# A change to a kernel

A Trainium2 kernel in raw Bass. Each change is traced through the code before it is run; then its result is given, and at the end why.

## The inputs

The reference program's inputs, by name, type and shape:

~~~text
L0_attn_a_x: float32 [4, 2048, 256]
L0_attn_a_Wq: float32 [256, 256]
L0_attn_a_Wk: float32 [256, 256]
L0_attn_a_Wv: float32 [256, 256]
L0_attn_a_Wo: float32 [256, 256]
L0_attn_b_Wq: float32 [256, 256]
L0_attn_b_bq: float32 [256]
L0_attn_b_Wk: float32 [256, 256]
L0_attn_b_bk: float32 [256]
L0_attn_b_Wv: float32 [256, 256]
L0_attn_b_bv: float32 [256]
L0_ffn_W_r: float32 [256, 256]
L0_ffn_W_k: float32 [256, 256]
L0_ffn_W_v: float32 [256, 256]
L0_ffn_mu_r: float32 [256]
L0_ffn_mu_k: float32 [256]
~~~

## The kernel

This version passes the check below. Parts that the changes do not touch are left out, as marked.

~~~python
from contextlib import ExitStack
import concourse.bass as bass
from concourse import mybir
F32 = mybir.dt.float32
BF16 = mybir.dt.bfloat16
ALU = mybir.AluOpType
ACT = mybir.ActivationFunctionType
AX = mybir.AxisListType
P = 128
B, T, C = 4, 2048, 256
H, D = 16, 16
CH = C // P
NK = 4
TC = T // NK
NJ = TC // P
G = 4
HG = H // G
VW = 32
# ... lines 19 to 24 stand in the diff
NPROD = len(Q_PART) * D
POS_STEP = 256
NPOS = T // POS_STEP * 3 + 3
FULL_ROWS = NPROD + NPOS + 3
BAND_ROWS = NPROD + 3
def start_at_one(eng, *semaphores):
    for s in semaphores:
        eng.sem_inc(s, 1)
def over_batches(eng, body):
    with eng.Fori(0, B - 1) as b:
        body(b, False)
    body(B - 1, True)
def project(nc, stage, consts, x, wq, wk, wv, bias, qk_parts, v_rows):
    with ExitStack() as ctx:
        def sb(name, shape, dt=F32):
            return ctx.enter_context(nc.sbuf_tensor(f"{stage}_{name}", shape, dt))
        def sem(name):
            return ctx.enter_context(nc.semaphore(f"{stage}_{name}"))
        def psum(name, shape):
# ... lines 44 to 53 left out
        held = sb("held", [P, 1])
# ... lines 55 to 131 left out
        def _(pool):
# ... lines 133 to 143 left out
            def norm(c, k):
                pool.wait_ge(aggr_done, c + 1)
                pool.tensor_tensor(vareps[:, k % 2], meanvar[:, k % 2, :, 1], eps[:], ALU.add).then_inc(vareps_done, 1)
# ... lines 147 to 169 left out
        def _(dve):
# ... lines 171 to 176 left out
            def norm(c, k, turn):
# ... lines 178 to 181 left out
                dve.memset(held[:], 0.0)
# ... lines 183 to 186 left out
                if not (isinstance(c, int) and c == 0):
# ... lines 188 to 195 left out
            def body(b, last):
                for k in range(NK):
# ... lines 198 to 200 left out
                    for i in range(4):
                        dve.wait_ge(qk_ready, 4 * c + i + 1)
                        dve.wait_ge(low_done, 1 + 4 * c)
                        dve.tensor_scalar(full[:, i], pQK[:, i], qk_bias[:, i // 2, i % 2:i % 2 + 1],
                                          0.25 if i < 2 else 1.0, ALU.add, ALU.mult).then_inc(full_done, 1)
                    for n in range(2):
# ... lines 207 to 209 left out
                        for j in range(2):
                            op = dve.tensor_tensor(
                                vst[:, k % 2, 2 * n + j, :, 0:D], pV[:, n, j].rearrange("p (h d) -> p h d", d=D),
                                v_bias[:].rearrange("p (h d) -> p h d", d=D), ALU.add)
                        op.then_inc(v_done, 1)
            over_batches(dve, body)
        @block.scalar
        def _(act):
            def copy_T(c, k):
                for h in range(CH):
                    act.wait_ge(xT_ready, 1 + 2 * c + h + 1)
                    if h == 0 and not (isinstance(c, int) and c == 0):
                        act.wait_ge(v_ready, 1 + 2 * (c - 1))
                    act.activation(xnT[:, k % 2, h], pT[:, h], ACT.Copy).then_inc(xnT_done, 1)
            copy_T(0, 0)
            def body(b, last):
                for k in range(NK):
                    c = b * NK + k
                    def high(i):
                        act.wait_ge(full_done, 1 + 4 * c + i + 1)
                        act.wait_ge(qk_stored[i], 1 + 16 * c)
                        act.activation(parts[:, i, 0], full[:, i], ACT.Copy).then_inc(high_done, 1)
                    def mid(i):
# ... lines 233 to 244 stand in the diff
            start_at_one(pe, xT_ready, v_ready)
            pe.wait_ge(w_loaded, 16 * n_w)
            def transpose(c, k):
                pe.wait_ge(xn_done, c + 1)
                pe.wait_ge(xnT_done, 2 * c)
                for h in range(CH):
                    for j in range(NJ):
                        last = pe.transpose(pT[:, h, j * P:(j + 1) * P], xn[:, k % 2, j, h * P:(h + 1) * P], ident[:])
                    last.then_inc(xT_ready, 1)
            transpose(0, 0)
            def body(b, last):
                for k in range(NK):
                    c = b * NK + k
                    pe.wait_ge(xnT_done, 2 * c + 2)
                    pe.wait_ge(full_done, 1 + 4 * c)
                    for i in range(4):
                        for h in range(CH):
                            mm = pe.matmul(pQK[:, i], w_sb[i // 2][:, h, i % 2 * P:(i % 2 + 1) * P],
                                           xnT[:, k % 2, h], start=(h == 0), stop=(h == CH - 1))
                        mm.then_inc(qk_ready, 1)
# ... lines 265 to 267 left out
                    for n in range(2):
                        for j in range(2):
                            t = 2 * n + j
                            for h in range(CH):
                                mm = pe.matmul(pV[:, n, j], xnT[:, k % 2, h, t * P:(t + 1) * P],
                                               w_sb[2][:, h], start=(h == 0), stop=(h == CH - 1))
                        mm.then_inc(v_ready, 1)
            over_batches(pe, body)
UNIT = [(q, t) for q in range(NK) for t in range(NJ * (q + 1))]
UNITS = len(UNIT)
CHUNK_ENDS = [NJ * (q + 1) * (q + 2) // 2 - 1 for q in range(NK)]
def unit_width(u):
    q, t = UNIT[u]
    return TC - max(0, t * P - q * TC)
def piece_width(i):
    h, t, s = PIECES[i]
    return min(TC, (t + 1) * P - s * TC)
def alternate(order):
    half = len(order) // 2
    return [i for pair in zip(order[half:][::-1], order[:half]) for i in pair]
def shares(unit_costs, piece_costs, by):
    whole, total, seen, done, out = sum(unit_costs[:by]), sum(piece_costs), 0, 0, []
    for u, cost in enumerate(unit_costs):
        seen += cost
        while done < len(piece_costs) and (sum(piece_costs[:done + 1]) <= total * seen / whole or u >= by - 1):
            done += 1
# ... lines 294 to 302 stand in the diff
def aux_count(n, q, flipped):
    return AUX * n + 1 + q + flipped
def attend_full(nc, stage, consts, qk_parts, v_rows, o_rows):
    with ExitStack() as ctx:
        def sb(name, shape, dt=F32):
            return ctx.enter_context(nc.sbuf_tensor(f"{stage}_{name}", shape, dt))
        def sem(name):
            return ctx.enter_context(nc.semaphore(f"{stage}_{name}"))
        def psum(name, shape):
            return ctx.enter_context(nc.psum_tensor(f"{stage}_{name}", shape, F32))
        q_op = [sb(f"q_op{g}", [FULL_ROWS, HG, T], BF16) for g in range(G)]
        k_op = [sb(f"k_op{g}", [FULL_ROWS, HG, T], BF16) for g in range(G)]
        v_sb = [sb(f"v_sb{i}", [P, TILES, HG, VW]) for i in range(2)]
        probs = sb("probs", [P, 2, HG, TC])
        ident = sb("ident", [P, P])
        identb = sb("identb", [P, P], BF16)
        mask_q = sb("mask_q", [P, P], BF16)
        mask_k = sb("mask_k", [P, P], BF16)
        maxes = sb("maxes", [P, HG, TILES, NK])
        negmax = sb("negmax", [P, P])
        max_rest = sb("max_rest", [HG * TILES, 2, P])
        max_parts = sb("max_parts", [HG * TILES, 3, P], BF16)
# ... lines 325 to 327 left out
        pS = psum("pS", [P, 2, 2, TC])
        pM = psum("pM", [P, 2, TC])
        pO = psum("pO", [P, TC])
        pX = psum("pX", [P, NJ, HG, VW])
        c_loaded = sem("c_loaded")
        qk_loaded = [sem(f"qk_loaded{g}") for g in range(G)]
        v_loaded = [sem(f"v_loaded{i}") for i in range(2)]
        max_loaded = sem("max_loaded")
        maxes_set = sem("maxes_set")
        s_ready = sem("s_ready")
        p_ready = sem("p_ready")
        p_used = sem("p_used")
        m_ready = sem("m_ready")
        m_used = sem("m_used")
        negmax_done = sem("negmax_done")
        split_step = sem("split_step")
        o_copied = sem("o_copied")
        aux_ready = sem("aux_ready")
        aux_free = sem("aux_free")
# ... lines 347 to 352 stand in the diff
            start_at_one(sp, o_stored)
            def load_qk(b, g):
                heads = slice(g * HG * D, (g + 1) * HG * D)
                for s in range(6):
                    for n, (dst, part) in enumerate(((q_op, Q_PART), (k_op, K_PART))):
                        sp.dma_start(dst[g][s * D:(s + 1) * D], qk_parts[n, b, part[s], heads].rearrange(
                            "(h d) t -> d h t", d=D)).then_inc(qk_loaded[g], 16)
                sp.dma_start(q_op[g][NPROD:NPROD + NPOS], consts["slopes"][g * HG:(g + 1) * HG].rearrange(
                    "h r t -> r h t")).then_inc(qk_loaded[g], 16)
            def load_v(b, g):
                sp.dma_start(v_sb[g % 2][:].rearrange("p t h d -> p t (h d)"),
                             v_rows[b, W:W + T, g * HG:(g + 1) * HG].rearrange("(t p) h d -> p t (h d)", p=P)
                             ).then_inc(v_loaded[g % 2], 16)
            for dst, name in ((ident, "ident"), (identb, "identb"), (mask_q, "mask_q"),
                              (mask_k, "mask_k")):
                sp.dma_start(dst[:], consts[name]).then_inc(c_loaded, 16)
            for g in range(G):
                for half in range(2):
                    sp.dma_start(k_op[g][NPROD:FULL_ROWS, 2 * half:2 * half + 2], consts["positions"].rearrange(
                        "r (a t) -> r a t", a=1).to_broadcast([NPOS + 3, 2, T])).then_inc(c_loaded, 16)
# ... lines 373 to 378 left out
            def store_max(n, g):
                sp.wait_ge(split_step, 4 * n + 4)
                for s in range(3):
                    row = FULL_ROWS - 3 + s
                    sp.dma_start(q_op[g][row:row + 1].rearrange("r h (t q) -> r (h t) q", q=P),
                                 max_parts[:, s]).then_inc(max_loaded, 16)
            store_max(0, 0)
            def body(b, last):
                for g in range(G):
                    n = b * G + g
                    for q in range(NK):
                        flipped = q == NK - 1 and not (last and g == G - 1)
                        if flipped:
                            store_max(n + 1, (g + 1) % G)
                        sp.wait_ge(aux_free, aux_count(n, q, flipped) + 1)
                        store_heads(sp, o_rows, o_norm, o_stored, b, g, q)
                    sp.wait_ge(p_used, UNITS * (n + 1) + 2)
                    if not last:
                        load_qk(b + 1, g)
                    if not (last and g >= 2):
                        load_v(b + (g + 2) // G, (g + 2) % G)
            over_batches(sp, body)
            sp.wait_ge(o_stored, 1 + 16 * B * G * NK)
# ... lines 402 to 423 stand in the diff
                pe.transpose(flat(pX)[:, 0:P], negmax[:], ident[:]).then_inc(aux_ready, 1)
            def turn_sums(n, q, flipped):
                pe.wait_ge(o_copied, 1 + NK * n + q + 1)
                pe.wait_ge(aux_free, aux_count(n, q, flipped))
                for j in range(NJ):
                    mm = pe.transpose(flat(pX)[:, j * P:(j + 1) * P], o_sb[:, j * P:(j + 1) * P], ident[:])
                mm.then_inc(aux_ready, 1)
            def scores(n, g, u, pair):
                q, t = UNIT[u]
                lo = max(0, t * P - q * TC)
                pe.wait_ge(p_ready, 2 * (UNITS * n + u) + pair + 1)
                for a in range(2):
                    h = 2 * pair + a
                    diag = t * P >= q * TC
                    mm = pe.matmul(pS[:, pair, a, lo:TC], k_op[g][:, h, t * P:(t + 1) * P],
                                   q_op[g][:, h, q * TC + lo:(q + 1) * TC], start=True, stop=not diag)
                    if diag:
                        mm = pe.matmul(pS[:, pair, a, lo:lo + P], identb[:], mask_k[:], start=False, stop=True)
                mm.then_inc(s_ready, 1)
            def values(n, g, u):
                q, t = UNIT[u]
                lo = max(0, t * P - q * TC)
                pe.wait_ge(p_ready, 2 * (UNITS * n + u + 1) + 2)
                if t == 0:
                    pe.wait_ge(o_copied, 1 + NK * n + q)
                for h in range(HG):
                    mm = pe.matmul(pO[VW * h:VW * (h + 1), lo:TC], v_sb[g % 2][:, t, h], probs[:, u % 2, h, lo:TC],
                                   start=(t == 0), stop=(u in CHUNK_ENDS))
# ... lines 452 to 458 stand in the diff
                    g, u = divmod(at, UNITS)
                    n = b * G + g
                    ahead = not (last and g == G - 1)
                    todo = []
                    if g < G:
                        if u == 0:
                            pe.wait_ge(max_loaded, 48 * (n + 1))
                            pe.wait_ge(v_loaded[g % 2], 16 * (b * 2 + g // 2 + 1))
                            if ahead:
                                pe.wait_ge(qk_loaded[(g + 1) % G], 16 * N_QK * (b + (g + 1) // G + 1))
                        todo = list(unit_pieces(u, PIECES_BY)) if ahead else []
                        cuts = [round(len(todo) * f) for f in (0, 0.2, 0.6)]
                        scores(n, g, u, 0)
                        for i in todo[cuts[0]:cuts[1]]:
                            piece(n + 1, (g + 1) % G, i)
                        scores(n, g, u, 1)
                        for i in todo[cuts[1]:cuts[2]]:
                            piece(n + 1, (g + 1) % G, i)
                        todo = todo[cuts[2]:]
                    if 1 <= at <= G * UNITS:
                        past, v = divmod(at - 1, UNITS)
                        values(b * G + past, past, v)
                    for i in todo:
                        piece(n + 1, (g + 1) % G, i)
                    if at >= 2 and (at - 2) % UNITS in CHUNK_ENDS:
                        past, v = divmod(at - 2, UNITS)
                        q = CHUNK_ENDS.index(v)
                        turn_sums(b * G + past, q, q == NK - 1 and not (last and past == G - 1))
                    if ahead and g < G and u == FLIP_AT:
                        flip_maxima(n + 1, aux_count(n, NK - 1, 0))
            over_batches(pe, body)
        @block.scalar
        def _(act):
            act.sem_inc(p_ready, 2)
            def body(b, last):
                for g in range(G):
                    n = b * G + g
                    for u in range(UNITS):
                        q, t = UNIT[u]
                        lo = max(0, t * P - q * TC)
                        act.wait_ge(p_used, UNITS * n + u + 1)
                        for pair in range(2):
                            act.wait_ge(s_ready, 2 * (UNITS * n + u) + pair + 1)
                            act.activation(probs[:, u % 2, 2 * pair:2 * pair + 2, lo:TC], pS[:, pair, :, lo:TC],
                                           ACT.Exp).then_inc(p_ready, 1)
            over_batches(act, body)
# ... lines 505 to 515 stand in the diff
                                  negate=True).then_inc(negmax_done, 1)
            def split_maxima(n, uses):
# ... lines 518 to 524 stand in the diff
                dve.wait_ge(p_used, UNITS * n + CHUNK_ENDS[q] + 1 + 2)
                dve.tensor_copy(o_sb[:], pO[:]).then_inc(o_copied, 1)
            def body(b, last):
                for at in range(G * UNITS + 2):
                    g, u = divmod(at, UNITS)
                    n = b * G + g
# ... lines 531 to 537 stand in the diff
                    if at >= 2 and (at - 2) % UNITS in CHUNK_ENDS:
                        past, v = divmod(at - 2, UNITS)
                        q = CHUNK_ENDS.index(v)
                        normalise(dve, b * G + past, q, q == NK - 1 and not (last and past == G - 1),
                                  pX, inv, o_norm, aux_ready, inv_done, o_stored, aux_free)
                    if ahead and u == MAX_AT:
                        finish_maxima(n + 1)
                    if ahead and u == FLIP_AT:
                        split_maxima(n + 1, aux_count(n, NK - 1, 0))
            over_batches(dve, body)
def flat(psum):
    return psum[:].rearrange("p j h d -> p (j h d)")
def normalise(dve, n, q, flipped, pX, inv, o_norm, aux_ready, inv_done, o_stored, aux_free):
    dve.wait_ge(aux_ready, aux_count(n, q, flipped) + 1)
    dve.reciprocal(inv[:], pX[:, :, :, D:D + 1]).then_inc(inv_done, 1)
    dve.wait_ge(inv_done, NK * n + q + 1)
    dve.wait_ge(o_stored, 1 + 16 * (NK * n + q))
    dve.tensor_tensor(o_norm[:], pX[:, :, :, 0:D], inv[:].to_broadcast([P, NJ, HG, D]), ALU.mult
                      ).then_inc(aux_free, 1)
def store_heads(sp, o_rows, o_norm, o_stored, b, g, q):
    sp.dma_start(o_rows[b, q * TC:(q + 1) * TC, g * HG * D:(g + 1) * HG * D].rearrange("(j p) c -> p j c", p=P),
                 o_norm[:].rearrange("p j h d -> p j (h d)")).then_inc(o_stored, 16)
def split_rows(dve, n, uses, pX, max_parts, max_rest, aux_ready, aux_free, max_loaded, split_step):
    flipped = flat(pX)[0:HG * TILES, 0:P]
    dve.wait_ge(aux_ready, uses + 1)
    dve.wait_ge(max_loaded, 48 * n)
    dve.tensor_copy(max_parts[:, 0], flipped).then_inc(split_step, 1)
    dve.wait_ge(split_step, 4 * n + 1)
    dve.tensor_tensor(max_rest[:, 0], flipped, max_parts[:, 0], ALU.subtract).then_inc(aux_free, 1)
    dve.wait_ge(aux_free, uses + 1)
    dve.tensor_copy(max_parts[:, 1], max_rest[:, 0]).then_inc(split_step, 1)
    dve.wait_ge(split_step, 4 * n + 2)
    dve.tensor_tensor(max_rest[:, 1], max_rest[:, 0], max_parts[:, 1], ALU.subtract).then_inc(split_step, 1)
    dve.wait_ge(split_step, 4 * n + 3)
# ... lines 572 to 578 stand in the diff
RING = 4
def attend_band(nc, stage, consts, qk_parts, v_rows, o_rows):
    with ExitStack() as ctx:
        def sb(name, shape, dt=F32):
            return ctx.enter_context(nc.sbuf_tensor(f"{stage}_{name}", shape, dt))
        def sem(name):
            return ctx.enter_context(nc.semaphore(f"{stage}_{name}"))
        def psum(name, shape):
            return ctx.enter_context(nc.psum_tensor(f"{stage}_{name}", shape, F32))
        q_op = [sb(f"q_op{g}", [BAND_ROWS, HG, T], BF16) for g in range(G)]
        k_op = [sb(f"k_op{g}", [BAND_ROWS, HG, W + T + W], BF16) for g in range(G)]
        v_sb = [sb(f"v_sb{i}", [P, KT, HG, VW]) for i in range(2)]
# ... lines 591 to 598 stand in the diff
        max_parts = sb("max_parts", [HG * TILES, 3, P], BF16)
        o_sb = sb("o_sb", [P, TC])
        inv = sb("inv", [P, NJ, HG, 1])
        o_norm = sb("o_norm", [P, NJ, HG, D])
        pS = psum("pS", [P, 2, HG, 2 * P])
        pM = psum("pM", [P, 2, 2, 2 * P])
        pO = psum("pO", [P, TC])
        pX = psum("pX", [P, NJ, HG, VW])
        c_loaded = sem("c_loaded")
        pads_set = sem("pads_set")
        qk_loaded = [sem(f"qk_loaded{g}") for g in range(G)]
        v_loaded = [sem(f"v_loaded{i}") for i in range(2)]
        max_loaded = sem("max_loaded")
        s_ready = sem("s_ready")
        p_ready = sem("p_ready")
        o_ready = sem("o_ready")
        m_ready = sem("m_ready")
        m_used = sem("m_used")
        negmax_done = sem("negmax_done")
        split_step = sem("split_step")
        o_copied = sem("o_copied")
        aux_ready = sem("aux_ready")
        aux_free = sem("aux_free")
# ... lines 622 to 627 stand in the diff
            start_at_one(sp, o_stored)
            def load_qk(b, g):
                heads = slice(g * HG * D, (g + 1) * HG * D)
                for s in range(6):
                    sp.dma_start(q_op[g][s * D:(s + 1) * D], qk_parts[0, b, Q_PART[s], heads].rearrange(
                        "(h d) t -> d h t", d=D)).then_inc(qk_loaded[g], 16)
                    sp.dma_start(k_op[g][s * D:(s + 1) * D, :, W:W + T], qk_parts[1, b, K_PART[s], heads].rearrange(
                        "(h d) t -> d h t", d=D)).then_inc(qk_loaded[g], 16)
            def load_v(b, g):
                sp.dma_start(v_sb[g % 2][:].rearrange("p t h d -> p t (h d)"),
                             v_rows[b, :, g * HG:(g + 1) * HG].rearrange("(t p) h d -> p t (h d)", p=P)
                             ).then_inc(v_loaded[g % 2], 16)
            for dst, name in ((ident, "ident"), (identb, "identb"), (mask_q, "band_q"),
                              (mask_k, "band_k")):
                sp.dma_start(dst[:], consts[name]).then_inc(c_loaded, 16)
            for g in range(G):
                sp.dma_start(k_op[g][NPROD:BAND_ROWS, :, W:W + T], consts["positions"][NPOS:NPOS + 3].rearrange(
                    "r (a t) -> r a t", a=1).to_broadcast([3, HG, T])).then_inc(c_loaded, 16)
            load_qk(0, 0)
# ... lines 647 to 651 left out
            def store_max(n, g):
                sp.wait_ge(split_step, 4 * n + 4)
                for s in range(3):
                    row = BAND_ROWS - 3 + s
                    sp.dma_start(q_op[g][row:row + 1].rearrange("r h (t q) -> r (h t) q", q=P),
                                 max_parts[:, s]).then_inc(max_loaded, 16)
            store_max(0, 0)
            def body(b, last):
                for g in range(G):
# ... lines 661 to 664 left out
                            store_max(n + 1, (g + 1) % G)
                        sp.wait_ge(aux_free, aux_count(n, q, flipped) + 1)
                        store_heads(sp, o_rows, o_norm, o_stored, b, g, q)
                    sp.wait_ge(o_ready, 1 + TILES * (n + 1))
                    if not last:
                        load_qk(b + 1, g)
                    if not (last and g >= 2):
                        load_v(b + (g + 2) // G, (g + 2) % G)
            over_batches(sp, body)
            sp.wait_ge(o_stored, 1 + 16 * B * G * NK)
        @block.gpsimd
        def _(pool):
            pool.memset(negmax[:, HG * TILES:], 0.0)
            for g in range(G):
                pool.memset(k_op[g][:, :, 0:W], 0.0)
                last = pool.memset(k_op[g][:, :, W + T:], 0.0)
            last.then_inc(pads_set, 1)
        @block.tensor
        def _(pe):
# ... lines 684 to 699 stand in the diff
                pe.transpose(flat(pX)[:, 0:P], negmax[:], ident[:]).then_inc(aux_ready, 1)
            def turn_sums(n, q, flipped):
                pe.wait_ge(o_copied, 1 + NK * n + q + 1)
                pe.wait_ge(aux_free, aux_count(n, q, flipped))
                for j in range(NJ):
                    mm = pe.transpose(flat(pX)[:, j * P:(j + 1) * P], o_sb[:, j * P:(j + 1) * P], ident[:])
                mm.then_inc(aux_ready, 1)
            def scores(n, g, j):
                lo, hi = (P if j == 0 else 0), (P if j == KT - 1 else 2 * P)
                edge = 0 if j == 0 else 2 if j == KT - 1 else 1
                pe.wait_ge(p_ready, KT * n + j + 1)
                for h in range(HG):
                    if h % 2 == 0:
                        pe.matmul(pS[:, (g * KT + j) % 2, h:h + 2, lo:hi], identb[:], mask_k[:, edge, :, lo:hi],
                                  start=True, stop=False)
                    mm = pe.matmul(pS[:, (g * KT + j) % 2, h, lo:hi], k_op[g][:, h, j * P:(j + 1) * P],
                                   q_op[g][:, h, (j - 1) * P + lo:(j - 1) * P + hi], start=False, stop=(h % 2 == 1))
                mm.then_inc(s_ready, 1)
            def values(n, g, t):
                pe.wait_ge(p_ready, KT * n + t + 2 + 2)
                if t % NJ == 0:
                    pe.wait_ge(o_copied, 1 + NK * n + t // NJ)
                for a in range(2):
                    for h in range(HG):
                        mm = pe.matmul(pO[VW * h:VW * (h + 1), t % NJ * P:(t % NJ + 1) * P], v_sb[g % 2][:, t + a, h],
                                       probs[:, (g * KT + t + a) % RING, h, P * (1 - a):P * (2 - a)],
                                       start=(a == 0), stop=(a == 1))
# ... lines 727 to 733 stand in the diff
                    g, j = divmod(at, KT)
                    n = b * G + g
                    ahead = g < G and not (last and g == G - 1)
                    if g < G:
                        if j == 0:
                            pe.wait_ge(max_loaded, 48 * (n + 1))
                            pe.wait_ge(v_loaded[g % 2], 16 * (b * 2 + g // 2 + 1))
                            if ahead:
                                pe.wait_ge(qk_loaded[(g + 1) % G], 16 * N_QK * (b + (g + 1) // G + 1))
                        scores(n, g, j)
                    todo = list(unit_pieces(j, BAND_PIECES_BY)) if ahead else []
                    for i in todo[:1]:
                        piece(n + 1, (g + 1) % G, i)
                    if at >= 2 and (at - 2) % KT < TILES:
                        past, t = divmod(at - 2, KT)
                        values(b * G + past, past, t)
                    for i in todo[1:]:
                        piece(n + 1, (g + 1) % G, i)
                    if at >= 3 and (at - 3) % KT in BAND_ENDS:
                        past, t = divmod(at - 3, KT)
                        q = BAND_ENDS.index(t)
                        turn_sums(b * G + past, q, q == NK - 1 and not (last and past == G - 1))
                    if ahead and j == BAND_FLIP_AT:
                        flip_maxima(n + 1, aux_count(n, NK - 1, 0))
            over_batches(pe, body)
        @block.scalar
        def _(act):
            act.sem_inc(p_ready, 2)
            def body(b, last):
                for at in range(G * KT):
                    g, j = divmod(at, KT)
                    n = b * G + g
                    lo, hi = (P if j == 0 else 0), (P if j == KT - 1 else 2 * P)
                    past, t = divmod(at - RING, KT)
                    done = TILES * past + min(t, TILES - 1) + 1 if at >= RING else 0
                    act.wait_ge(o_ready, 1 + b * (G * TILES) + done)
                    act.wait_ge(s_ready, KT * n + j + 1)
                    act.activation(probs[:, at % RING, :, lo:hi], pS[:, at % 2, :, lo:hi], ACT.Exp
                                   ).then_inc(p_ready, 1)
            over_batches(act, body)
# ... lines 774 to 791 stand in the diff
                dve.wait_ge(o_ready, 1 + TILES * n + NJ * (q + 1))
                dve.tensor_copy(o_sb[:], pO[:]).then_inc(o_copied, 1)
            def body(b, last):
                for at in range(G * KT + 2):
                    g, j = divmod(at, KT)
                    n = b * G + g
# ... lines 798 to 804 stand in the diff
                    if at >= 3 and (at - 3) % KT in BAND_ENDS:
                        past, t = divmod(at - 3, KT)
                        q = BAND_ENDS.index(t)
                        normalise(dve, b * G + past, q, q == NK - 1 and not (last and past == G - 1),
                                  pX, inv, o_norm, aux_ready, inv_done, o_stored, aux_free)
                    if ahead and j == BAND_MAX_AT:
                        finish_maxima(n + 1)
                    if ahead and j == BAND_FLIP_AT:
                        split_maxima(n + 1, aux_count(n, NK - 1, 0))
            over_batches(dve, body)
def mix(nc, stage, consts, x, o_rows, wo, wr, wk, wv, mu_r, mu_k, out):
    with ExitStack() as ctx:
        def sb(name, shape, dt=F32):
            return ctx.enter_context(nc.sbuf_tensor(f"{stage}_{name}", shape, dt))
        def sem(name):
            return ctx.enter_context(nc.semaphore(f"{stage}_{name}"))
        def psum(name, shape):
            return ctx.enter_context(nc.psum_tensor(f"{stage}_{name}", shape, F32))
        wr_sb, wk_sb, wv_sb = [sb(f"w{n}_sb", [P, CH, C]) for n in "rkv"]
# ... lines 824 to 833 left out
        held = sb("held", [P, 1])
# ... lines 835 to 916 left out
        def _(pool):
# ... lines 918 to 922 left out
            def norm(c, k):
                pool.wait_ge(aggr_done, c + 1)
                pool.tensor_tensor(vareps[:, k % 2], meanvar[:, k % 2, :, 1], eps[:], ALU.add).then_inc(vareps_done, 1)
                pool.wait_ge(vareps_done, c + 1)
                pool.tensor_tensor(rstd[:, k % 2], vareps[:, k % 2], power[:], ALU.pow).then_inc(rstd_done, 1)
            def differ(c, k):
# ... lines 929 to 931 left out
                pool.tensor_tensor(xnT[:, k % 2, :, 0:1], before, zero[:], ALU.add).then_inc(edge_done, 1)
# ... lines 933 to 938 left out
            def body(b, last):
                for k in range(NK):
# ... lines 941 to 949 left out
                    for n in range(2):
                        pool.wait_ge(prod_done, 1 + 2 * c + n + 1)
                        pool.tensor_tensor(x2[:, k % 2, 2 * n:2 * n + 2], x1[:, k, 2 * n:2 * n + 2], prod[:, n],
                                           ALU.add).then_inc(x2_done, 1)
            over_batches(pool, body)
        @block.vector
        def _(dve):
            start_at_one(dve, blend_done, prod_done)
            def residual(c, k, loads):
                dve.wait_ge(x_loaded[k % 2], 32 * loads)
                for n in range(2):
# ... lines 961 to 963 left out
                    if n == 0 and not (isinstance(c, int) and c < 3):
                        dve.wait_ge(x2_done, 1 + 2 * (c - 2))
                    op = dve.tensor_tensor(x1[:, k % NK, tiles], xt[:, k % 2, tiles],
                                           ot[:, k % 2, tiles] if wo is None else pA[:, n], ALU.add)
# ... lines 968 to 973 left out
                dve.memset(held[:], 0.0)
# ... lines 975 to 977 left out
            def normal(c, k):
                dve.wait_ge(rstd_done, c + 1)
                if not (isinstance(c, int) and c < 2):
# ... lines 981 to 985 left out
            def blend(c, k):
                dve.wait_ge(step_done, c + 1)
                for n, (dst, used) in enumerate(((xk, k_ready), (xr, r_ready))):
                    if not (isinstance(c, int) and c == 0):
                        dve.wait_ge(used, 1 + 2 * (c - 1))
                    for h in range(CH):
                        op = dve.scalar_tensor_tensor(
                            out=dst[:, k % 2, h], in0=step[:, h], scalar=mu[:, n, h:h + 1],
                            in1=xnT[:, k % 2, h, 0:TC], op0=ALU.mult, op1=ALU.add)
# ... lines 995 to 1052 left out
        def _(pe):
            start_at_one(pe, k_ready, r_ready, mv_ready)
            pe.wait_ge(w_loaded, 16 * N_W)
            def turn_heads(c, k, loads):
# ... lines 1057 to 1060 left out
                for h in range(CH):
                    for j in range(NJ):
                        mm = pe.transpose(pA[:, h].rearrange("p a c -> p (a c)")[:, j * P:(j + 1) * P],
                                          ot[:, k % 2, j, h * P:(h + 1) * P], ident[:])
                    mm.then_inc(oT_ready, 1)
            def project_heads(c):
# ... lines 1067 to 1069 left out
                for n in range(2):
                    for a in range(2):
                        t = 2 * n + a
                        for h in range(CH):
                            mm = pe.matmul(pA[:, n, a], oT[:, h, t * P:(t + 1) * P], wo_sb[:, h],
                                           start=(h == 0), stop=(h == CH - 1))
                    mm.then_inc(a_ready, 1)
            def transpose(c, k):
                pe.wait_ge(xn_done, c + 1)
                pe.wait_ge(xnT_done, 2 * c)
                for h in range(CH):
                    for j in range(NJ):
                        mm = pe.transpose(pT[:, h, j * P:(j + 1) * P], xn[:, k % 2, j, h * P:(h + 1) * P], ident[:])
                    mm.then_inc(xT_ready, 1)
            def rows_by(weights, lhs, dst, ready):
                for n in range(2):
                    for a in range(2):
                        t = 2 * n + a
                        for h in range(CH):
                            mm = pe.matmul(dst[:, n, a], lhs[:, h, t * P:(t + 1) * P], weights[:, h],
                                           start=(h == 0), stop=(h == CH - 1))
                    mm.then_inc(ready, 1)
# ... lines 1092 to 1095 left out
            def body(b, last):
                for k in range(NK):
# ... lines 1098 to 1102 left out
                    for m in range(CH):
                        for h in range(CH):
                            mm = pe.matmul(pKV[:, m].rearrange("p a c -> p (a c)"), wk_sb[:, h, m * P:(m + 1) * P],
                                           xk[:, k % 2, h], start=(h == 0), stop=(h == CH - 1))
                        mm.then_inc(k_ready, 1)
# ... lines 1108 to 1133 left out
def constants():
    import numpy as np
    bf16 = mybir.dt.np(BF16)
    def three_parts(a):
        parts = []
        for _ in range(3):
            parts.append(a.astype(bf16))
            a = a - parts[-1].astype(np.float32)
        return parts
    p = np.arange(P)
    eye = np.eye(P, dtype=np.float32)
    slope = three_parts(np.array([2.0 ** (-8.0 * h / H) for h in range(1, H + 1)], np.float32))
    pos = np.arange(T)
    slopes = np.zeros((H, NPOS, T), bf16)
    positions = np.ones((NPOS + 3, T), bf16)
    for s in range(T // POS_STEP):
        for i in range(3):
            slopes[:, 3 * s + i, s * POS_STEP:(s + 1) * POS_STEP] = slope[i][:, None]
            positions[3 * s + i] = (pos // P * P - s * POS_STEP).astype(bf16)
    for i in range(3):
        slopes[:, NPOS - 3 + i] = slope[i][:, None]
        positions[NPOS - 3 + i] = (pos % P).astype(bf16)
    def masked(valid):
        return np.where(valid, 0.0, NEG).astype(bf16)
    c = np.arange(2 * P)
    band = (c[None, :] >= p[:, None]) & (c[None, :] - p[:, None] <= P)
    left, right = c[None, :] >= W, c[None, :] < 3 * W
    lower, upper = p[:, None] >= W, p[:, None] < W
    band_q = np.stack([masked(np.stack(v, 1)) for v in ((band & left, band), (band, band), (band, band & right))], 1)
    band_k = np.stack([masked(np.stack(v, 1)) for v in ((band & lower,) * 2, (band,) * 2, (band & upper,) * 2)], 1)
# ... lines 1164 to 1170 stand in the diff
def kernel(**inputs):
    import numpy as _np
    import concourse.bacc as _bacc
    from concourse import mybir as _mybir
    from concourse.bass_utils import run_bass_kernel_spmd as _run
    nc = _bacc.Bacc("TRN2", target_bir_lowering=False, num_devices=1)
    arrays = {}
    def given(name, a):
        arrays[name] = _np.ascontiguousarray(a)
        return nc.dram_tensor(name, a.shape, _mybir.dt.from_np(a.dtype), kind="ExternalInput").ap()
    ins = {n: given(f"in_{n}", _np.asarray(a).T if n in _TRANSPOSED else _np.asarray(a)) for n, a in inputs.items()}
    consts = {n: given(f"const_{n}", a) for n, a in constants().items()}
    out = nc.dram_tensor("out_x", (B, T, C), F32, kind="ExternalOutput").ap()
    build(nc, ins, consts, out)
    r = _run(nc, [arrays], core_ids=[0])
    return r.results[0]["out_x"]
~~~

## The check

Each version is built for the chip and then run in the instruction-level simulator with its race detector on. The run must end, and the outputs must be finite and agree with the reference within bounds. A version can fail by a data race, a semaphore race, a deadlock, NaN or inf, wrong values, a read of memory that it has not written, or a refusal by the build. The simulator fills memory that was never written with NaN and refuses most reads of bytes that still belong to an earlier tile.

## Change 1, to the kernel above

~~~diff
--- before.py
+++ after.py
@@ -19,6 +19,7 @@
 TILES = T // P
 W = 64
 EPS = 1e-5
+LOWEST = -3e38
 NEG = -1e30
 Q_PART = [0, 0, 1, 1, 0, 2]
 K_PART = [0, 1, 0, 1, 2, 0]
@@ -233,12 +234,14 @@
                         act.wait_ge(rest_done, 4 * c + i + 1)
                         act.activation(parts[:, i, 1], rest[:, i], ACT.Copy).then_inc(mid_done, 1)
                     high(0)
-                    for i in range(1, 4):
-                        high(i)
-                        mid(i - 1)
-                    mid(3)
+                    high(1)
+                    mid(0)
+                    high(2)
+                    high(3)
                     if not (last and k == NK - 1):
                         copy_T(c + 1, k + 1)
+                    for i in range(1, 4):
+                        mid(i)
             over_batches(act, body)
         @block.tensor
         def _(pe):
@@ -294,9 +297,10 @@
         out.append(done)
     return out
 PIECES = alternate([(h, t, s) for t in range(TILES) for s in range(t // NJ + 1) for h in range(HG)])
-MAX_AT = UNITS - 4
+MAX_AT = UNITS - 6
 FLIP_AT = MAX_AT + 1
 PIECES_BY = shares([unit_width(u) for u in range(UNITS)], [piece_width(i) + 60 for i in range(len(PIECES))], MAX_AT)
+LEAD_BANKS = 6
 AUX = NK + 1
 def unit_pieces(u, by):
     return range(by[u - 1] if u else 0, by[u])
@@ -347,6 +351,9 @@
         inv_done = sem("inv_done")
         o_stored = sem("o_stored")
         N_C, N_QK = 4 + 2 * G, 13
+        def lead_bank(i):
+            i = i % LEAD_BANKS
+            return pM[:, i] if i < 2 else pS[:, i // 2 - 1, i % 2]
         block = ctx.enter_context(nc.Block())
         @block.sync
         def _(sp):
@@ -402,22 +409,23 @@
         @block.gpsimd
         def _(pool):
             pool.memset(negmax[:, HG * TILES:], 0.0)
-            pool.memset(maxes[:], -3e38).then_inc(maxes_set, 1)
+            pool.memset(maxes[:], LOWEST).then_inc(maxes_set, 1)
         @block.tensor
         def _(pe):
             pe.sem_inc(p_used, 2)
             pe.wait_ge(c_loaded, 16 * N_C)
-            def piece(n, g, i):
+            def piece_into(bank, g, i):
                 h, t, s = PIECES[i]
-                w = min(TC, (t + 1) * P - s * TC)
-                if not (isinstance(n, int) and n == 0 and i < 2):
-                    pe.wait_ge(m_used, len(PIECES) * n + i - 1)
+                w = piece_width(i)
                 diag = s == t // NJ
-                mm = pe.matmul(pM[:, i % 2, 0:w], q_op[g][0:FULL_ROWS - 3, h, t * P:(t + 1) * P],
+                mm = pe.matmul(bank[:, 0:w], q_op[g][0:FULL_ROWS - 3, h, t * P:(t + 1) * P],
                                k_op[g][0:FULL_ROWS - 3, h, s * TC:s * TC + w], start=True, stop=not diag)
                 if diag:
-                    mm = pe.matmul(pM[:, i % 2, w - P:w], identb[:], mask_q[:], start=False, stop=True)
+                    mm = pe.matmul(bank[:, w - P:w], identb[:], mask_q[:], start=False, stop=True)
                 mm.then_inc(m_ready, 1)
+            def piece(n, g, i):
+                pe.wait_ge(m_used, len(PIECES) * n + i - 1)
+                piece_into(pM[:, i % 2], g, i)
             def flip_maxima(n, uses):
                 pe.wait_ge(negmax_done, n + 1)
                 pe.wait_ge(aux_free, uses)
@@ -452,7 +460,9 @@
                 mm.then_inc(p_used, 1)
             pe.wait_ge(qk_loaded[0], 16 * N_QK)
             for i in range(len(PIECES)):
-                piece(0, 0, i)
+                if i >= LEAD_BANKS:
+                    pe.wait_ge(m_used, i - LEAD_BANKS + 1)
+                piece_into(lead_bank(i), 0, i)
             flip_maxima(0, 0)
             def body(b, last):
                 for at in range(G * UNITS + 2):
@@ -505,11 +515,10 @@
         @block.vector
         def _(dve):
             start_at_one(dve, o_copied)
-            def piece(n, i):
+            def piece(n, i, bank):
                 h, t, s = PIECES[i]
-                w = min(TC, (t + 1) * P - s * TC)
                 dve.wait_ge(m_ready, len(PIECES) * n + i + 1)
-                dve.reduce_max(maxes[:, h, t, s:s + 1], pM[:, i % 2, 0:w], AX.X).then_inc(m_used, 1)
+                dve.reduce_max(maxes[:, h, t, s:s + 1], bank[:, 0:piece_width(i)], AX.X).then_inc(m_used, 1)
             def finish_maxima(n):
                 dve.wait_ge(m_used, len(PIECES) * (n + 1))
                 dve.tensor_reduce(negmax[:, 0:HG * TILES], maxes[:].rearrange("p h t s -> p (h t) s"), AX.X, ALU.max,
@@ -518,7 +527,7 @@
                 split_rows(dve, n, uses, pX, max_parts, max_rest, aux_ready, aux_free, max_loaded, split_step)
             dve.wait_ge(maxes_set, 1)
             for i in range(len(PIECES)):
-                piece(0, i)
+                piece(0, i, lead_bank(i))
             finish_maxima(0)
             split_maxima(0, 0)
             def copy_sums(n, q):
@@ -531,7 +540,7 @@
                     ahead = g < G and not (last and g == G - 1)
                     if ahead:
                         for i in unit_pieces(u, PIECES_BY):
-                            piece(n + 1, i)
+                            piece(n + 1, i, pM[:, i % 2])
                     if at >= 1 and (at - 1) % UNITS in CHUNK_ENDS:
                         past, v = divmod(at - 1, UNITS)
                         copy_sums(b * G + past, CHUNK_ENDS.index(v))
@@ -572,7 +581,7 @@
     dve.tensor_copy(max_parts[:, 2], max_rest[:, 1]).then_inc(split_step, 1)
 KT = TILES + 1
 BAND_PIECES = [(h, t) for t in range(0, TILES, 2) for h in range(HG)]
-BAND_MAX_AT = KT - 3
+BAND_MAX_AT = KT - 4
 BAND_FLIP_AT = BAND_MAX_AT + 1
 BAND_PIECES_BY = shares([1] * KT, [1] * len(BAND_PIECES), BAND_MAX_AT)
 BAND_ENDS = [NJ * (q + 1) - 1 for q in range(NK)]
@@ -591,8 +600,10 @@
         probs = sb("probs", [P, RING, HG, 2 * P])
         ident = sb("ident", [P, P])
         identb = sb("identb", [P, P], BF16)
-        mask_q = sb("mask_q", [P, 3, 2, 2 * P], BF16)
+        mask_q = sb("mask_q", [P, 3, 2, 2 * P])
         mask_k = sb("mask_k", [P, 3, 2, 2 * P], BF16)
+        held = sb("held", [P, LEAD_BANKS])
+        masked = sb("masked", [P, LEAD_BANKS, 2, 2 * P], BF16)
         maxes = sb("maxes", [P, HG, TILES])
         negmax = sb("negmax", [P, P])
         max_rest = sb("max_rest", [HG * TILES, 2, P])
@@ -622,6 +633,9 @@
         inv_done = sem("inv_done")
         o_stored = sem("o_stored")
         N_C, N_QK = 4 + G, 12
+        def lead_bank(i):
+            i = i % LEAD_BANKS
+            return pM[:, i] if i < 2 else pS[:, i // 2 - 1, i % 2 * 2:i % 2 * 2 + 2]
         block = ctx.enter_context(nc.Block())
         @block.sync
         def _(sp):
@@ -684,16 +698,15 @@
             start_at_one(pe, o_ready)
             pe.wait_ge(c_loaded, 16 * N_C)
             pe.wait_ge(pads_set, 1)
+            def piece_into(bank, g, i):
+                h, t = BAND_PIECES[i]
+                for a in range(2):
+                    mm = pe.matmul(bank[:, a], q_op[g][0:NPROD, h, (t + a) * P:(t + a + 1) * P],
+                                   k_op[g][0:NPROD, h, (t + a) * P:(t + a + 2) * P], start=(a == 0), stop=(a == 1))
+                mm.then_inc(m_ready, 1)
             def piece(n, g, i):
-                h, t = BAND_PIECES[i]
-                if not (isinstance(n, int) and n == 0 and i < 2):
-                    pe.wait_ge(m_used, len(BAND_PIECES) * n + i - 1)
-                edge = 0 if t == 0 else 2 if t == TILES - 2 else 1
-                pe.matmul(pM[:, i % 2], identb[:], mask_q[:, edge], start=True, stop=False)
-                for a in range(2):
-                    mm = pe.matmul(pM[:, i % 2, a], q_op[g][0:NPROD, h, (t + a) * P:(t + a + 1) * P],
-                                   k_op[g][0:NPROD, h, (t + a) * P:(t + a + 2) * P], start=False, stop=(a == 1))
-                mm.then_inc(m_ready, 1)
+                pe.wait_ge(m_used, len(BAND_PIECES) * n + i - 1)
+                piece_into(pM[:, i % 2], g, i)
             def flip_maxima(n, uses):
                 pe.wait_ge(negmax_done, n + 1)
                 pe.wait_ge(aux_free, uses)
@@ -727,7 +740,9 @@
                 mm.then_inc(o_ready, 1)
             pe.wait_ge(qk_loaded[0], 16 * N_QK)
             for i in range(len(BAND_PIECES)):
-                piece(0, 0, i)
+                if i >= LEAD_BANKS:
+                    pe.wait_ge(m_used, i - LEAD_BANKS + 1)
+                piece_into(lead_bank(i), 0, i)
             flip_maxima(0, 0)
             def body(b, last):
                 for at in range(G * KT + 2):
@@ -774,18 +789,24 @@
         @block.vector
         def _(dve):
             start_at_one(dve, o_copied)
-            def piece(n, i):
+            def piece(n, i, bank):
                 h, t = BAND_PIECES[i]
+                edge = 0 if t == 0 else 2 if t == TILES - 2 else 1
                 dve.wait_ge(m_ready, len(BAND_PIECES) * n + i + 1)
-                dve.reduce_max(maxes[:, h, t:t + 2], pM[:, i % 2], AX.X).then_inc(m_used, 1)
+                dve.memset(held[:, i % LEAD_BANKS:i % LEAD_BANKS + 1], 0.0)
+                for a in range(2):
+                    op = dve.tensor_tensor_reduce(masked[:, i % LEAD_BANKS, a], bank[:, a], mask_q[:, edge, a], 1.0, LOWEST,
+                                                  ALU.add, ALU.max, accum_out=maxes[:, h, t + a:t + a + 1])
+                op.then_inc(m_used, 1)
             def finish_maxima(n):
                 dve.wait_ge(m_used, len(BAND_PIECES) * (n + 1))
                 dve.tensor_scalar(negmax[:, 0:HG * TILES], maxes[:].rearrange("p h t -> p (h t)"), -1.0, None, ALU.mult
                                   ).then_inc(negmax_done, 1)
             def split_maxima(n, uses):
                 split_rows(dve, n, uses, pX, max_parts, max_rest, aux_ready, aux_free, max_loaded, split_step)
+            dve.wait_ge(c_loaded, 16 * N_C)
             for i in range(len(BAND_PIECES)):
-                piece(0, i)
+                piece(0, i, lead_bank(i))
             finish_maxima(0)
             split_maxima(0, 0)
             def copy_sums(n, q):
@@ -798,7 +819,7 @@
                     ahead = g < G and not (last and g == G - 1)
                     if ahead:
                         for i in unit_pieces(j, BAND_PIECES_BY):
-                            piece(n + 1, i)
+                            piece(n + 1, i, pM[:, i % 2])
                     if at >= 2 and (at - 2) % KT in BAND_ENDS:
                         past, t = divmod(at - 2, KT)
                         copy_sums(b * G + past, BAND_ENDS.index(t))
@@ -1164,7 +1185,7 @@
     return {
         "ident": eye, "identb": eye.astype(bf16),
         "mask_q": masked(p[None, :] <= p[:, None]), "mask_k": masked(p[None, :] >= p[:, None]),
-        "slopes": slopes, "positions": positions, "band_q": band_q, "band_k": band_k,
+        "slopes": slopes, "positions": positions, "band_q": band_q.astype(np.float32), "band_k": band_k,
     }
 _TRANSPOSED = {"L0_attn_a_Wq", "L0_attn_a_Wk", "L0_attn_a_Wv", "L0_attn_a_Wo", "L0_ffn_W_r", "L0_ffn_W_k",
                "L0_ffn_W_v"}
~~~

### Trace

1. Hunks in order.
- Constants: `LOWEST = -3e38` is added.
- `project`, ScalarE: the order becomes high(0), high(1), mid(0), high(2), high(3), `copy_T`, mid(1..3). This touches `parts`, `xnT`, `high_done`, `mid_done`, `xnT_done`.
- Full attention: `MAX_AT` goes from 36 to 34, `FLIP_AT` becomes 35, and `LEAD_BANKS = 6`. `lead_bank` maps the first pieces over `pM` and `pS`; `piece` splits into `piece_into` and a waiting form; DVE's `piece` takes a bank.
- Band attention: `BAND_MAX_AT` goes from 14 to 13. `mask_q` becomes fp32; `held` and `masked` are new. The mask matmul is removed from PE, and DVE's `reduce_max` becomes `tensor_tensor_reduce` with `accum_out`. DVE gains a wait on `c_loaded`; `lead_bank` is used here too.
- `constants`: `band_q` becomes float32.

2. ScalarE order in `project`. Each mid(i) still follows high(i) on the same queue, so the wait `qk_stored[i], 1 + 16 * c` in high(i) also precedes the write of `parts[:, i, 1]`. Question: can `copy_T(c + 1)`, now ahead of mid(1), wait for something that needs mid(1)? It waits for `xT_ready` and for `v_ready` at 1 + 2c, which is the previous chunk's values. PE's `transpose(c + 1)` waits `xn_done` c+2 and `xnT_done` 2c+2, and the second comes from the earlier copy. PE's QK matmuls wait `full_done` 1 + 4c, the previous chunk. In DVE's body, the only place for norm(c+1) ahead of the four `full` writes is lines 198 to 200, and the later gap stands inside the value loop. The GpSimd order (147 to 169) is left out, so whether it places rstd behind a low part cannot be read. No printed line makes a cycle.

3. Bank map, full attention. i%6 = 0, 1 gives `pM[:, 0]`, `pM[:, 1]`; 2, 3, 4, 5 give `pS[:, 0, 0]`, `[0, 1]`, `[1, 0]`, `[1, 1]`. Each slice is 512 fp32, or 2 KiB: six distinct banks. PIECES holds 4 × (4+8+12+16) = 160 entries. PE at i=6 waits `m_used` 1 (piece 0 reduced); at i=80, 75 (pieces to 74); at i=159, 154 (pieces to 153). Each is the former user of that bank. DVE waits `m_ready` i+1 and uses the same `lead_bank(i)`.

4. Leaving the lead phase. Does `scores(0, 0, 0, 0)` overwrite a `pS` bank that DVE still reads? PE first runs `flip_maxima(0, 0)`, which waits `negmax_done` 1. DVE sets that after `m_used` 160, so every lead read is over. Piece 0 of n=1 waits 159 and writes `pM[:, 0]`, last used by i=156; piece 1 waits 160, bank last used by i=157. The removed guard for n == 0 and i < 2 concerned only the lead pieces, which now have their own guard, and the loops call `piece` with n+1 at least 1.

5. Earlier flip, full attention. UNITS = 40 and CHUNK_ENDS = [3, 11, 23, 39]. PE turns sums at u = 5, 13, 25 and at 1 of the next group. The flip at 35 lies between q=2 and q=3, matching `aux_count(n, 3, 0)` = 5n+4, with q=3 at 5n+5. `shares(..., MAX_AT)` finishes all pieces at u=33; DVE finishes maxima at 34. SP stores q=2 first and then runs `store_max`. The order of uses of `pX` is intact.

6. Earlier flip, band. KT = 17, pieces end at j=12, finish is at 13, flip at 14. BAND_ENDS = [3, 7, 11, 15], so PE turns q=2 at at=14, the same trip as the flip. Does the flip come first? `turn_sums` stands above `flip_maxima` in the body, and DVE's `normalise` stands above `split_maxima`. The flip waits `aux_free` 5n+4, which normalise of q=2 supplies. Turning q=2 needs `o_copied` 1+4n+3, set by DVE at at=13 after `o_ready` 1+16n+12, which PE's values(t=11) supplies at at=13. The chain advances in one direction.

7. Band bank map. `pS` is [P, 2, 4, 256]; `pS[:, i // 2 - 1, 0:2]` and `[2:4]` are 2 KiB each, on bank boundaries. There are 32 pieces; PE waits i−5 from i=6 up to 26 at i=31. The last slots 30 and 31 use `pM` 0 and 1. Piece 0 of n=1 waits 31, so index 30 is done; piece 1 waits 32.

8. Removed mask matmul. It opened the whole bank; now a=0 has start=True on columns 0..255 and a=1 has start=False on 256..511. Does a=1 add to old contents? The Trainium skill's PSUM page states that the first matmul's flag clears the bits of the whole 2 KiB bank on the quadrants written, and a matmul without it overwrites where the bit is clear. Both outputs cover 128 partitions, so a=1 overwrites. Correct, and nothing else is open in that bank.

9. DVE's new instruction. in0 is PSUM fp32, in1 is SBUF fp32: one PSUM input, within the limit on the PSUM page. All operands start at partition 0 and have shape [P, 256]; `accum_out` is [P, 1] fp32 in `maxes`. Add then max, from LOWEST, gives the masked row maximum. The bf16 `masked` is never read. Were the maximum taken after rounding, it would only shift the subtracted constant, which cancels in the normalisation. The Trainium skill does not say what the builder checks about a bf16 main output beside an fp32 accumulator; the accumulating operand itself is fp32 and the operator is max.

10. Rewrites of `masked` and `held`. Slot i%6 was last used by piece i−6. In the lead, `m_ready` i+1 implies PE saw `m_used` i−5, so that piece had completed. Later, PE's wait is stricter (i−1). Across groups, slot 0 was used by piece 30 and slot 1 by piece 31, both covered by `finish_maxima` and the `pX` exchange. The a=0 accumulator write precedes the a=1 instruction on DVE's FIFO, and `finish_maxima` waits for 32(n+1).

11. Who writes `mask_q` before DVE reads it? SP's DMA, counted in `c_loaded`. The list makes 4 loads and the positions make 4, so N_C = 8, and `dve.wait_ge(c_loaded, 16 * N_C)` precedes the first piece. Source and tile are both fp32, so no cast on SP's queue. Edge 0/1/2 matches the removed matmul.

12. Space. `mask_q` grows 3072 B, `masked` takes 6144 B, `held` 24 B; the band total comes to about 190.8 thousand bytes, against about 208 KiB. PSUM stays at 8 banks.

13. Forecast. The riskiest new access is the lead pieces' use of `pS`; `pe.wait_ge(negmax_done, n + 1)` in `flip_maxima` closes it. What remains open is a builder objection to the new reduce and the unseen GpSimd order in `project`; no printed line supports either. The version should pass.

Verdict before the run: it passes the check (chance of passing: 77 in 100).

### Result

The version passed the check.

## Why change 1 passed

A near version deadlocked:

~~~text
DeadlockException: Deadlock detected!
simulate(): machine quiescent with 20 timeline(s) still parked — deadlock:
  Core 0: DVE waits for PE, PE waits for DVE.
  The program has branches, so an instruction said to be still to come may never run.
  Core 0: DVE is stuck at I-27903 (RegisterAlu, just before kernel.py:573): band_aux_ready (Sem218) is 3 and must be >= 5. PE I-23447 (Matmult, kernel.py:718) adds 1 on each pass of its loop, and PE is stuck in that
~~~

From that version to this one:

~~~diff
--- before.py
+++ after.py
@@ -582,5 +582,5 @@
 KT = TILES + 1
 BAND_PIECES = [(h, t) for t in range(0, TILES, 2) for h in range(HG)]
-BAND_MAX_AT = KT - 5
+BAND_MAX_AT = KT - 4
 BAND_FLIP_AT = BAND_MAX_AT + 1
 BAND_PIECES_BY = shares([1] * KT, [1] * len(BAND_PIECES), BAND_MAX_AT)
~~~

The easiest place to break is the earlier maxima flip in the band attention. KT is 17, so `BAND_MAX_AT = KT - 4` is 13 and the flip falls in trip 14. BAND_ENDS is [3, 7, 11, 15], and PE turns q=2 when `at - 3` is 11, also trip 14. In that trip `turn_sums` stands above `flip_maxima`, and on DVE `normalise` stands above `split_maxima`, so the count the flip waits for, `aux_count(n, NK - 1, 0)` = 5n+4, is reachable: normalise of q=2 supplies it.

The near version has `BAND_MAX_AT = KT - 5`: the flip and split fall in trip 13, one before the turn of q=2. For n=0, PE then waits in `flip_maxima` for `aux_free` 4 with only 3 supplied (first flip, q=0, q=1). DVE, in `split_rows`, waits for `aux_ready` at `uses + 1` = 5. The message prints exactly that: `band_aux_ready` is 3 and must be >= 5, PE and DVE waiting on each other. The PE wait itself is likely, as the message does not name it.

The rule comes from the code: the flip's count assumes three earlier uses of `pX` in the group, so those turns must be issued first on both queues. The full attention keeps it with room: q=2 turns at 25, the flip is at 35. Nothing here is a chip run.

The trace in hindsight. Step 6 decided it: it put the turn of q=2 and the flip in the same trip, 14, asked which comes first, and closed it with the order of both bodies and `aux_free` 5n+4. The near version's run confirms that this is the edge. Step 13 named the lead pieces' use of `pS` as the riskiest access instead; its closing line does hold. The pass settles, for the builder and simulator, the bf16 `masked` output beside an fp32 accumulator left open in step 9, and the ScalarE order in step 2, which rested on left-out GpSimd lines. Step 9's remark on rounding before the maximum was a supposition, and the pass does not tell which reading holds.

To carry over. When a step that waits on a fixed use count of a shared PSUM tile is moved earlier in an unrolled loop, list the trip of every use that count includes and check that each stands before it on both the producing and the consuming queue, also within the same trip.
